# A change to a kernel

A Trainium2 kernel in raw Bass. Each change is traced through the code before it is run; then its result is given, and at the end why.

## The inputs

The reference program's inputs, by name, type and shape:

~~~text
x: float32 [8, 100, 512]
ctx_1024: float32 [8, 722, 512]
mask_BxS2_bk0: bool [8, 722]
L0_ffn_gate: float32 [512, 16]
L0_ffn_W1: float32 [16, 512, 1024]
L0_ffn_b1: float32 [16, 1024]
L0_ffn_W2: float32 [16, 1024, 512]
L0_ffn_b2: float32 [16, 512]
L1_xattn_ln_x_g: float32 [512]
L1_xattn_ln_x_b: float32 [512]
L1_xattn_ln_l_g: float32 [512]
L1_xattn_ln_l_b: float32 [512]
L1_xattn_q_gamma: float32 [64]
L1_xattn_k_gamma: float32 [64]
L1_xattn_W_q: float32 [512, 512]
L1_xattn_W_kv: float32 [512, 1024]
L1_xattn_W_out: float32 [512, 512]
L1_xattn_b_out: float32 [512]
L1_ffn_Wg: float32 [4, 512]
L1_ffn_bg: float32 [4]
L1_ffn_Wi: float32 [2048, 512]
L1_ffn_Wo: float32 [512, 2048]
L1_ffn_A: float32 [4, 4, 512]
L1_ffn_B: float32 [4, 2048, 4]
~~~

## The kernel

This version passes the check below. Parts that the changes do not touch are left out, as marked.

~~~python
import numpy as np
import concourse.bass as bass
from concourse import mybir
from contextlib import ExitStack
FP32 = mybir.dt.float32
BF16 = mybir.dt.bfloat16
I32 = mybir.dt.int32
U32 = mybir.dt.uint32
ALU = mybir.AluOpType
ACT = mybir.ActivationFunctionType
AX = mybir.AxisListType.X
B, S, D = 8, 100, 512
C = 722
P = 128
KD = D // P
# ... lines 16 to 21 left out
NB = P // B
BL = -(-C // NB)
SK = 1
ST = S + SK * (NB - 1)
PAD = ST - S
CP = NB * BL
E_N, H = 16, 1024
HJ = H // P
TOPK = 3
SLOT_TILES = B * S * TOPK // P + E_N
XT = B * S
KC = P
NK = KC + S
NG = 3
# ... lines 36 to 38 left out
def allocator(nc, ctx):
# ... lines 40 to 44 left out
    def sb(name, shape, dt=FP32):
        return ctx.enter_context(nc.sbuf_tensor(name, shape, dt))
    def pb(name, shape):
        n = 1
        for m in shape[1:]:
            n *= m
        bank = ctx.enter_context(nc.psum_tensor(name, [P, 512], FP32))[0:shape[0], 0:n]
        return bank if len(shape) == 2 else bank.rearrange("p (a b) -> p a b", b=shape[2])
    def sem(name):
        used.append(nc.alloc_semaphore(name))
        return used[-1]
    return sb, pb, sem
def make_linker(eng, sem):
    def link(ins):
        sem[1] += 1
        ins.then_inc(sem[0], 1)
        eng.wait_ge(sem[0], sem[1])
    return link
def keep_awake(pe, bank, square, n):
    for i in range(n):
        pe.matmul(bank[:, 0:P], square[:, :], square[:, :], start=True, stop=True)
def distances(nc, io, res):
    ctx = ExitStack()
    with ctx:
        sb, pb, sem = allocator(nc, ctx)
        x_sb, ident = res["x"], res["ident"]
        ones = res["ones"]
# ... lines 72 to 92 left out
        cq_ok, half_ok, cs_ok, aa_mm = sem("cq_ok"), sem("half_a"), sem("cs_a"), sem("aa_mm")
# ... lines 94 to 103 left out
        tot, off = sb("tot_k", [P, CT, B]), sb("off_k", [P, CT + 1, B])
# ... lines 105 to 157 left out
        def _(pool):
# ... lines 159 to 168 left out
            pool.affine_select(out=lower[:, :], in_=lower[:, :], compare_op=ALU.is_gt, fill=0.0, base=0,
                               pattern=[[1, P]], channel_multiplier=-1).then_inc(tri_ok, 1)
# ... lines 171 to 173 left out
            pool.iota(slots_row[:, :], pattern=[[1, KC]], base=0, channel_multiplier=0,
                      allow_small_or_imprecise_dtypes=True).then_inc(slots_set, 1)
# ... lines 176 to 246 left out
        def _(act):
            def keep_T(b):
                act.wait_ge(tp_ok, b + 1)
                act.activation(xlT[:, :, b * S:(b + 1) * S], tp[b % 2][:, :, 0:S], ACT.Copy, scale=-2.0).then_inc(xt_ok, 1)
# ... lines 251 to 329 left out
def warp(nc, io, res):
    ctx = ExitStack()
    with ctx:
        sb, pb, sem = allocator(nc, ctx)
        ctx_rows, fill, ident = res["ctx_rows"], res["fill"], res["ident"]
# ... lines 335 to 339 left out
        NC, NO = 2 * BL + 1, 2 * BL + 2
        code = res["reach_mem"][:, 0:ST * NC // 2 + 1].bitcast(BF16)[:, 0:ST * NC].rearrange("p (s c) -> p s c", c=NC)
# ... lines 342 to 357 left out
        idxf, t128, base = sb("idxf", [P, B]), sb("t128", [P, B]), sb("base_k", [P, B])
# ... lines 359 to 363 left out
        spare = ctx_rows[:, 3 * CT:4 * CT, :]
# ... lines 365 to 451 left out
        def keep_constants(pool):
            pool.iota(where[:, :, 0], pattern=[[0, CT]], base=0, channel_multiplier=1,
                      allow_small_or_imprecise_dtypes=True).then_inc(cs, 1)
            pool.iota(where[:, :, 1], pattern=[[1, CT]], base=0, channel_multiplier=0,
                      allow_small_or_imprecise_dtypes=True).then_inc(cs, 1)
            pool.memset(onesw[:, :], 1.0).then_inc(cs, 1)
            pool.iota(base[:, :], pattern=[[C, B]], base=0, channel_multiplier=0,
                      allow_small_or_imprecise_dtypes=True).then_inc(cs, 1)
# ... lines 460 to 482 left out
        def gather(pool):
            for b in range(B):
                pool.indirect_dma_start(out=kept[:, b, :], out_offset=None, in_=io["ctx"].rearrange("b c d -> (b c) d"),
                                        in_offset=bass.IndirectOffsetOnAxis(ap=res["idx_k"][:, b:b + 1], axis=0)).then_inc(g_in[b], 16)
# ... lines 487 to 517 left out
        def keep_rows_T(act, n):
# ... lines 519 to 521 left out
            for k in range(KD):
                ins = act.activation(lnT[n % 2][:, k, :], turned_x[:, k * P:(k + 1) * P], ACT.Identity,
                                     scale=vec_w[:, 0, k:k + 1], bias=vec_w[:, 1, k:k + 1])
# ... lines 525 to 655 left out
        def _(pool):
# ... lines 657 to 668 left out
            for b in range(B):
                pool.affine_select(out=reach[:, 0, 0:1], in_=reach[:, 0, 0:1], compare_op=ALU.not_equal, fill=0.0, base=-NB * b,
                                   pattern=[[0, 1]], channel_multiplier=1).then_inc(edge_ok, 1)
# ... lines 672 to 677 left out
            for b in range(B):
                pool.affine_select(out=lastrow[:, b:b + 1], in_=lastrow[:, b:b + 1], compare_op=ALU.not_equal, fill=1.0,
                                   base=-(NB * b + NB - 1), pattern=[[0, 1]], channel_multiplier=1).then_inc(edge0, 1)
            pool.memset(code[:, :, 0:1], -1.0).then_inc(const_ok, 1)
# ... lines 682 to 733 left out
        def _(dve):
# ... lines 735 to 754 left out
            dve.tensor_scalar(code[:, q0:q1, NC - 2:0:-2], own_sum[:, :, :], 2.0, -1.0, ALU.mult, ALU.add)
            dve.tensor_scalar(code[:, q0:q1, NC - 3:1:-2], own_sum[:, :, 1:BL], -2.0, -1.0, ALU.mult, ALU.add)
            dve.tensor_scalar(code[:, q0:q1, NC - 1], own_sum[:, :, 0], -1.0, None, ALU.is_gt)
# ... lines 758 to 760 left out
            link(dve.tensor_reduce(seed[:, :], lastrow[:, :], AX, ALU.add))
            r = 2 * (BL - last_rows)
            link(dve.tensor_copy(enter[:, r:r + 1], seed[:, :]))
            for n in range(ST):
# ... lines 765 to 776 left out
                dve.tensor_tensor_scan(walk[:, q, 1:NO], code[:, q, :], enter[:, :], walk[:, q, 0:1],
# ... lines 778 to 780 left out
        ins = dve.bn_stats(stats[:, i, :], src[:, i, :])
    link(ins)
    for i in range(n):
        ins = dve.bn_aggr(mv[:, i, :], stats[:, i, :])
    link(ins)
def route(nc, io, res):
    ctx = ExitStack()
    with ctx:
        sb, pb, sem = allocator(nc, ctx)
        x_sb, ctx_rows, ident, ones = res["x"], res["ctx_rows"], res["ident"], res["ones"]
        NPF = 2
        pathb = res["pathb"]
        pathf = res["cost_mem"][:, B * D:B * D + NPF * CT * S].rearrange("p (t s) -> p t s", s=S)
        gate_w = sb("gate_w", [P, KD, E_N])
# ... lines 795 to 837 stand in the diff
        def store_path(eng, b):
            blocks = bass.AP(tensor=res["path"].tensor, offset=b * CP * ST + ST - S, ap=[[BL * ST - SK, NB], [1, BL * ST - SK]])
            eng.dma_start(blocks, res["path_sb"][b * NB:(b + 1) * NB, :, :].rearrange("p a s -> p (a s)")[:, 0:BL * ST - SK]).then_inc(p_out[b], 16)
        @block.sync
        def _(sp):
# ... lines 843 to 849 left out
            sp.dma_start(gate_w[:, :, :], io["gate"].rearrange("(k p) e -> p k e", p=P)).then_inc(gate_in, 16)
            sp.dma_start(res["W_first"], io["W1"][0].rearrange("(k p) h -> p k h", p=P)).then_inc(res["w1_in"][0], 16)
            sp.dma_start(res["W_second"], io["W2"][0].rearrange("(j p) d -> p j d", p=P)).then_inc(res["w2_in"][0], 16)
            for b in range(B):
                sp.wait_ge(xn_ok, b + 1)
                sp.dma_start(res["sum_d"][b * S:(b + 1) * S, :], x_sb[:, b, :]).then_inc(kept_rows, 16)
                sp.dma_start(res["xn_d"][b * S:(b + 1) * S, :], xn[:, b, :]).then_inc(kept_rows, 16)
            sp.wait_ge(kept_rows, 32 * B)
        @block.gpsimd
# ... lines 859 to 890 stand in the diff
        def _(pe):
            def along_path(b):
                pe.wait_ge(res["rows_in"][b], 32)
                pe.wait_ge(pathf_ok, b + 1)
                if b >= 2:
                    pe.wait_ge(x_ok, b - 1)
                for t in range(CT):
                    r = CR[t]
                    ins = pe.matmul(px[b % 2][:, :], pathf[0:r, b % NPF * CT + t, :], ctx_rows[0:r, b * CT + t, :], start=t == 0, stop=t == CT - 1)
                ins.then_inc(px_ok, 1)
            def turn(b):
# ... lines 902 to 904 left out
                for k in range(KD):
                    ins = pe.transpose(pt[b % 2][:, k, 0:S], xn[:, b, k * P:(k + 1) * P], ident[0:S, 0:S])
                ins.then_inc(pt_ok, 1)
# ... lines 908 to 940 stand in the diff
                store_path(act, b)
            for b in range(B):
                act.wait_ge(var_ok, b + 1)
# ... lines 944 to 953 stand in the diff
                if b >= NPF:
                    dve.wait_ge(px_ok, b - NPF + 1)
                dve.tensor_copy(pathf[:, m:m + CT - 1, :], pathb[:, n:n + CT - 1, :])
                dve.tensor_copy(pathf[0:CR[-1], m + CT - 1, :], pathb[0:CR[-1], n + CT - 1, :]).then_inc(pathf_ok, 1)
            for b in range(NPF):
                widen(b)
            def keep_T(b):
                dve.wait_ge(pt_ok, b + 1)
# ... lines 962 to 967 stand in the diff
                if b + NPF < B:
                    widen(b + NPF)
                dve.wait_ge(x_ok, b + 1)
                link(dve.bn_stats(stats[:, b, :], x_sb[:, b, :]))
                link(dve.bn_aggr(mv[:, b, :], stats[:, b, :]))
                dve.tensor_scalar(rstd[:, b:b + 1], mv[:, b, 1:2], EPS, None, ALU.add).then_inc(var_ok, 1)
                dve.wait_ge(st_ok, b + 1)
                link(dve.reciprocal(rstd[:, b:b + 1], rstd[:, b:b + 1]))
# ... lines 976 to 1041 stand in the diff
    x_sb, ident = res["x"], res["ident"]
    W1 = [res["W_first"], res["shared"][:, 0:KD * H].rearrange("p (k h) -> p k h", h=H)]
    W2 = [res["W_second"], res["shared"][:, KD * H:2 * KD * H].rearrange("p (j d) -> p j d", d=D)]
    b1 = sb("b1", [P, E_N * HJ])
    pieces = res["att"]
    b2 = [pieces[:, 4 + u, :] for u in range(2)]
    xgT, xg = res["tiles"], res["xg_sb"]
    hT = pieces[:, 0:2, :].rearrange("p t d -> p (t d)").rearrange("p (j s) -> p j s", s=P)
    raw, y = pieces[:, 2, :], pieces[:, 3, :]
    from_row, to_row = sb("from_row", [P, 1], I32), sb("to_row", [P, 1], I32)
    NH = 4
    ph = [bank[i][:, 0:P] for i in range(NH)]
    py = bank[4]
    ptx = bank[5:7]
    w1_in, w2_in, xg_in = res["w1_in"], res["w2_in"], res["xg_in"]
# ... lines 1057 to 1061 left out
    first_tile = res["table"]
    def tiles_of(eng, e):
        a = eng.value_load(first_tile[0:1, bass.ds(e, 1)], min_val=0, max_val=SLOT_TILES - 1)
        b = eng.value_load(first_tile[0:1, bass.ds(e + 1, 1)], min_val=1, max_val=SLOT_TILES)
        return a, b
    def expert_sp(sp):
        def bias(e, u):
            sp.dma_start(b2[u][:, :], io["b2"][bass.ds(e, 1), :].broadcast_to([P, D])).then_inc(w2_in[u], 16)
        def load(e, u):
            sp.dma_start(W1[u][:, :, :], io["W1"][bass.ds(e, 1), :, :].rearrange("o (k p) h -> p (o k) h", p=P)).then_inc(w1_in[u], 16)
            sp.dma_start(W2[u][:, :, :], io["W2"][bass.ds(e, 1), :, :].rearrange("o (j p) d -> p (o j) d", p=P)).then_inc(w2_in[u], 16)
# ... lines 1073 to 1078 left out
        sp.dma_start(res["bout"][:, :], io["bout"].rearrange("(o d) -> o d", o=1).broadcast_to([S, D])).then_inc(res["vec_in"], 16)
        with sp.Fori(2, E_N - 1, 2) as e:
            for u in range(2):
                done = sp.value_load(first_tile[0:1, bass.ds(e + (u - 1), 1)], min_val=1, max_val=SLOT_TILES)
                sp.wait_ge(py_rd, done + 1)
                load(e + u, u)
        done = sp.value_load(first_tile[0:1, E_N - 1:E_N], min_val=1, max_val=SLOT_TILES)
# ... lines 1086 to 1094 left out
    def expert_pe(pe):
# ... lines 1096 to 1099 left out
        for i in range(2):
            pe.wait_ge(xg_in[i], 16)
            turn(ptx[i], xg[:, i, :])
        with pe.Fori(0, E_N - 1, 2) as e:
            for u in range(2):
                t0, t1 = tiles_of(pe, e + u)
                with pe.Fori(t0, t1) as w:
                    pe.wait_ge(w1_in[u], 8 * e + 16)
                    pe.wait_ge(xt_ok, w + 1)
                    for j in range(HJ + 2):
                        if j < HJ:
                            pe.wait_ge(relu_ok, 8 * w + j + 1)
                            for k in range(KD):
                                ins = pe.matmul(ph[j % NH][:, :], W1[u][:, k, j * P:(j + 1) * P],
                                                xgT[:, bass.ds(w, 1), k * P:(k + 1) * P].rearrange("p o t -> p (o t)"), start=k == 0, stop=k == KD - 1)
# ... lines 1115 to 1123 left out
                        if j == 4:
                            pe.wait_ge(xg_in[2], 16 * w + 16)
                            pe.wait_ge(xt_ok, w + 2)
                            turn(ptx[0], xg[:, 2, :])
    def expert_act(act):
# ... lines 1129 to 1133 left out
        with act.Fori(0, E_N - 1, 2) as e:
            for u in range(2):
                t0, t1 = tiles_of(act, e + u)
                with act.Fori(t0, t1) as w:
                    for j in range(HJ):
                        act.wait_ge(h_mm, 8 * w + j + 1)
                        act.activation(hT[:, j, :], ph[j % NH][:, :], ACT.Relu,
                                       bias=b1[:, bass.ds((e + u) * HJ + j, 1)]).then_inc(relu_ok, 1)
                        if j == 5:
                            act.wait_ge(xt_mm, w + 3)
                            act.copy(xgT[:, bass.ds(w + 2, 1), :].rearrange("p o t -> p (o t)"), ptx[0][:, :]).then_inc(xt_ok, 1)
    def expert_dve(dve):
# ... lines 1146 to 1148 left out
        dve.tensor_scalar(kb[:, :, 0:KC], res["fill"][:, :, :], -BIG, BIG, ALU.mult, ALU.add)
        dve.memset(kb[:, :, KC:NK], 0.0)
        with dve.Fori(0, E_N - 1, 2) as e:
            for u in range(2):
                t0, t1 = tiles_of(dve, e + u)
                with dve.Fori(t0, t1) as w:
# ... lines 1155 to 1158 left out
                    dve.tensor_tensor(raw[:, :], py[:, :], b2[u][:, :], ALU.add).then_inc(py_rd, 1)
                    dve.wait_ge(py_rd, w + 2)
                    dve.wait_ge(y_free, w + 1)
# ... lines 1162 to 1167 stand in the diff
            pool.tensor_copy(from_row[:, :], res["gidx"][:, bass.ds(w + 3, 1)]).then_inc(from_ok, 1)
            pool.tensor_copy(to_row[:, :], res["oidx"][:, bass.ds(w, 1)]).then_inc(to_ok, 1)
            pool.wait_ge(from_ok, w + 1)
            pool.sem_inc(took, 1)
            pool.indirect_dma_start(out=xg[:, 2, :], out_offset=None, in_=res["xn_d"],
                                    in_offset=bass.IndirectOffsetOnAxis(ap=from_row[:, 0:1], axis=0)).then_inc(xg_in[2], 16)
# ... lines 1174 to 1177 left out
            pool.indirect_dma_start(out=res["sum_d"], out_offset=bass.IndirectOffsetOnAxis(ap=to_row[:, 0:1], axis=0),
                                    in_=y[:, :], in_offset=None, compute_op=ALU.add).then_inc(y_out, 16)
# ... lines 1180 to 1182 left out
def attend(nc, io, res):
    ctx = ExitStack()
    with ctx:
        sb, pb, sem = allocator(nc, ctx)
        x_sb, ident, lat, att = res["x"], res["ident"], res["lat"], res["att"]
# ... lines 1188 to 1194 left out
        lnT, qT = res["xT"], sb("qT", [P, KD, XT])
# ... lines 1196 to 1211 left out
        bank = [pb(f"ba{i}", [P, D]) for i in range(8)]
        turn_b, val_b, qk_b, sum_b = bank[0:2], bank[2:4], bank[4:7], bank[7]
# ... lines 1214 to 1220 left out
        (s_mm, least_ok, exp_ok, p_mm, pv_mm, rt_ok, o_ok, ot_mm, ot_ok, w_mm, out_ok) = (sem(n + "_h") for n in (
# ... lines 1222 to 1244 left out
        def _(sp):
# ... lines 1246 to 1251 left out
            sp.dma_start(res["bgx"][:, 0:E_L], io["bg"].rearrange("(o e) -> o e", o=1).broadcast_to([S, E_L])).then_inc(w_in, 16)
# ... lines 1253 to 1257 left out
        def _(pool):
# ... lines 1259 to 1273 left out
            pool.iota(res["iota_f"][:, :], pattern=[[1, E_L]], base=0, channel_multiplier=0,
                      allow_small_or_imprecise_dtypes=True).then_inc(const0, 1)
# ... lines 1276 to 1287 left out
        def _(pe):
# ... lines 1289 to 1316 left out
            def head_means(j):
# ... lines 1318 to 1322 left out
                pe.matmul(sum_b[:, 0:NH2], mean_of[:, :], sq[j % 2][:, :], start=True, stop=True).then_inc(n_mm, 1)
# ... lines 1324 to 1334 left out
            def probs_T(p):
# ... lines 1336 to 1344 left out
                for j in range(2):
                    pe.wait_ge(exp_ok, 2 * p + j + 1)
# ... lines 1347 to 1399 left out
            def spread_weights(k):
# ... lines 1401 to 1405 left out
                    pe.wait_ge(lt_ok, 1)
                pe.matmul(bank[1 - k][:, 0:NH2], res["ones"][0:S, :], res["wdiag"][k].rearrange("p b s -> p (b s)"), start=True, stop=True).then_inc(wb_mm, 1)
            expert_pe(pe)
# ... lines 1409 to 1417 stand in the diff
            value_rows(1)
            for j in range(2 * NG2):
                group(j)
# ... lines 1421 to 1463 left out
        def _(act):
            def keep_T(b):
                if b == 0:
                    act.wait_ge(res["vec_in"], 48)
                act.wait_ge(t_mm, b + 1)
                for k in range(KD):
                    ins = act.activation(lnT[:, k, b * S:(b + 1) * S], turn_b[b % 2][:, k * P:k * P + S], ACT.Identity,
                                         scale=vec[:, 2, k:k + 1], bias=vec[:, 3, k:k + 1])
                ins.then_inc(ln_ok, 1)
            def keep_values(b):
                act.wait_ge(v_mm, b + 1)
                act.activation(att[0:S, b, :], val_b[b % 2][0:S, :], ACT.Copy).then_inc(v_ok, 1)
# ... lines 1476 to 1483 left out
            def head_roots(j):
# ... lines 1485 to 1487 left out
                act.activation(inv[j % 2][:, :], sum_b[:, 0:NH2], ACT.Sqrt).then_inc(inv_ok, 1)
            def soft(i):
# ... lines 1490 to 1492 left out
                act.activation(pr[i % DEEP][:, 0:NK], sc[i % DEEP], ACT.Exp, bias=least[:, i:i + 1], scale=-1.0,
                               accum_out=total[:, i:i + 1]).then_inc(exp_ok, 1)
            def keep_probs(p):
# ... lines 1496 to 1498 left out
                act.activation(prT[p % 2][:, :, :], bp[p % 2], ACT.Copy).then_inc(pt_ok[1], 1)
            def keep_sums(b):
# ... lines 1501 to 1503 left out
                act.activation(oT[:, :, :], bo[b % 2][:, :].rearrange("p (k s) -> p k s", k=KD)[:, :, 0:S], ACT.Copy).then_inc(ot_ok, 1)
            def keep_x(b, i):
                act.wait_ge(x_mm, b + 1)
                act.wait_ge(v_mm, B)
                act.activation(xT[:, :, b * S:(b + 1) * S], bank[i][:, :].rearrange("p (k s) -> p k s", k=KD)[:, :, 0:S],
                               ACT.Copy).then_inc(xt_ok, 1)
# ... lines 1510 to 1537 left out
            for p in range(PAIRS + PB):
# ... lines 1539 to 1543 left out
                if p == TAIL + 1:
                    act.wait_ge(lt_mm, 1)
                    act.activation(lowT[:, 0:NH2], bank[0][:, 0:NH2], ACT.Copy).then_inc(lt_ok, 1)
                if p == TAIL + 2:
                    act.wait_ge(wb_mm, 2)
                    act.activation(wb[1][:, 0:NH2], bank[0][:, 0:NH2], ACT.Copy).then_inc(wb_ok[1], 1)
# ... lines 1550 to 1666 left out
def full_batches(io, res, sb, sem, bank, spare_cols):
    NT = CT + 1
# ... lines 1669 to 1672 left out
    ident, x_sb = res["ident"], res["x"]
# ... lines 1674 to 1676 left out
    spare = [res["tiles"][:, B + i * NT:B + (i + 1) * NT, :] for i in range(3)]
# ... lines 1678 to 1788 left out
    def full_dve(dve):
# ... lines 1790 to 1794 left out
        def body(b, r):
# ... lines 1796 to 1869 left out
            for h in range(HEADS):
                take()
                for i, bank in enumerate((b0, b1)):
                    dve.tensor_tensor_reduce(out=sc[:, i * HALF:(i + 1) * HALF], in0=bank[0:S, 0:HALF], in1=bias[:, i * HALF:(i + 1) * HALF],
                                             scale=1.0, scalar=3e38, op0=ALU.add, op1=ALU.min, accum_out=low[:, i:i + 1])
# ... lines 1875 to 1926 left out
class head_parts:
    def __init__(self, res):
        self.res = res
        self.sub_ok, self.exp_ok = res["head_sub"], res["head_exp"]
# ... lines 1931 to 1936 left out
        link(dve.tensor_reduce(self.rows("lmax", g), lga, AX, ALU.max))
        dve.tensor_tensor(score, lga, self.wide("lmax", g), ALU.subtract).then_inc(self.sub_ok, 1)
# ... lines 1939 to 1945 left out
        link(dve.tensor_reduce(self.rows("lsum", g), score, AX, ALU.add))
        link(dve.reciprocal(self.rows("lsum", g), self.rows("lsum", g)))
        link(dve.tensor_tensor(score, score, self.wide("lsum", g), ALU.mult))
    def two_best(self, dve, link, g):
        score, top, topi = (self.rows(n, g) for n in ("score", "top", "topi"))
# ... lines 1951 to 1956 left out
    def one_hot(self, dve, link, g):
        topf, hot = self.rows("topf", g), [h[:, g * B // 2:(g + 1) * B // 2, :] for h in self.res["hot"]]
        link(dve.tensor_copy(topf, self.rows("topi", g)))
# ... lines 1960 to 1974 left out
def feed_forward(nc, io, res):
    ctx = ExitStack()
    with ctx:
        sb, pb, sem = allocator(nc, ctx)
        x_sb, ident, ones = res["x"], res["ident"], res["ones"]
# ... lines 1980 to 2039 left out
        def _(pe):
# ... lines 2041 to 2075 left out
            def base(i):
# ... lines 2077 to 2136 left out
        def _(dve):
# ... lines 2138 to 2141 left out
            dve.tensor_scalar(xn[:, LAST % 2, :], x_sb[:, LAST, :], res["mv_f"][:, LAST, 0:1], res["rs"][:, LAST:B], ALU.subtract, ALU.mult).then_inc(xn_ok, 1)
# ... lines 2143 to 2186 left out
def build(nc, io, scratch):
    ctx = ExitStack()
    with ctx:
        sb, pb, sem = allocator(nc, ctx)
        res = dict(scratch)
# ... lines 2192 to 2198 stand in the diff
        res["xg_sb"] = sb("xg_sb", [P, NG, D])
        res["Wmem"] = sb("Wmem", [P, 2 * KD * H])
        res["W_first"] = res["Wmem"][:, 0:KD * H].rearrange("p (k h) -> p k h", h=H)
        res["W_second"] = res["Wmem"][:, KD * H:2 * KD * H].rearrange("p (j d) -> p j d", d=D)
        res["w1_in"], res["w2_in"] = [sem(f"w1_in{u}") for u in range(2)], [sem(f"w2_in{u}") for u in range(2)]
        res["xg_in"] = [sem(f"xg_in{i}") for i in range(NG)]
        res["table"] = sb("table", [S, E_N + 2], I32)
        res["flag"], res["runs"], res["few"] = sb("flags", [P, B + 1], I32), sb("runs_n", [P, B + 1], I32), sb("few", [P, B])
# ... lines 2207 to 2212 left out
        res["dve_chain"] = [sem("dve_chain"), 0]
        res["sel"] = res["Wmem"][:, 0:B * CT * KC // 2].bitcast(BF16).rearrange("p (b t c) -> p b t c", t=CT, c=KC)
        with ExitStack() as rows:
            res["cost_mem"] = rows.enter_context(nc.sbuf_tensor("cost_mem", [P, (BL + 1) * ST], FP32))
            distances(nc, io, res)
            res["reach_mem"] = rows.enter_context(nc.sbuf_tensor("reach_mem", [P, (ST + 1) * (BL + 1)], FP32))
            res["ctx_rows"] = rows.enter_context(nc.sbuf_tensor("ctx_rows", [P, B * CT, D], FP32))
            res["path_sb"] = res["ctx_rows"][:, (B - 1) * CT:B * CT, :].rearrange("p t d -> p (t d)")[:, 0:BL * ST // 2].bitcast(BF16).rearrange("p (a s) -> p a s", s=ST)
            res["pathb"] = res["reach_mem"][:, 0:B * CT * S // 2].bitcast(BF16).rearrange("p (t s) -> p t s", s=S)
            with nc.sbuf_tensor("keysT1", [P, D], FP32) as keysT1:
# ... lines 2223 to 2237 left out
def kernel(**inputs):
# ... lines 2239 to 2243 left out
    ctx_rows = _np.ascontiguousarray(inputs["ctx_1024"])
    arrays = {"x": _np.ascontiguousarray(inputs["x"]), "ctx": ctx_rows,
# ... lines 2246 to 2263 left out
    sc = {"dist": nc.dram_tensor("dist", (8, CP, ST), FP32, kind="Internal").ap(),
          "xn_d": nc.dram_tensor("xn_d", (XT, D), FP32, kind="Internal").ap(),
          "sum_d": nc.dram_tensor("sum_d", (XT + P, D), FP32, kind="Internal").ap(),
          "k_d": nc.dram_tensor("k_d", (8, P, D), FP32, kind="Internal").ap(),
          "v_d": nc.dram_tensor("v_d", (8, P, D), FP32, kind="Internal").ap(),
          "path": nc.dram_tensor("path", (8, CP, ST), BF16, kind="Internal").ap()}
# ... lines 2270 to 2272 left out
~~~

## The check

Each version is built for the chip and then run in the instruction-level simulator with its race detector on. The run must end, and the outputs must be finite and agree with the reference within bounds. A version can fail by a data race, a semaphore race, a deadlock, NaN or inf, wrong values, a read of memory that it has not written, or a refusal by the build. The simulator fills memory that was never written with NaN and refuses most reads of bytes that still belong to an earlier tile. The race detector takes semaphore waits and drains, with what follows from them, as order. Queue order serves between TensorE's matmuls and transposes, except in the row-tile case below; on another engine it does not order a compute instruction's write after an earlier compute instruction's read, whatever the distance. It also counts as data races, when nothing orders them, two engines on one PSUM bank and 32-partition quadrant, reads included; two matmuls from different row tiles of one tiling mode into one bank and quadrant; and two Pool instructions in which different Q7 cores both read or both write the same 16 partitions, the cores being counted from each operand's start partition. A wait on an engine's compute instruction covers its earlier compute instructions. Most reads of SBUF or PSUM bytes last written under another tensor's name are refused, padding included.

## Change 1, to the kernel above

~~~diff
--- before.py
+++ after.py
@@ -795,43 +795,47 @@
         xn = res["cost_mem"][0:S, 0:B * D].rearrange("p (b d) -> p b d", d=D)
         stats, mv, rstd = sb("stats_c", [S, B, 6]), sb("mv_c", [S, B, 2]), sb("rstd_c", [S, B])
         xnT = [res["xg_sb"][:, i, 0:KD * S].rearrange("p (k s) -> p k s", k=KD) for i in range(2)]
-        logit = sb("logit", [S, B, E_N])
-        prob = sb("prob", [S, B, E_N])
-        lmax, lsum = sb("lmax", [S, B]), sb("lsum", [S, B])
-        top = sb("top", [S, B, 8])
-        topi = sb("topi", [S, B, 8], U32)
-        topf = sb("topf", [S, B, 8])
-        tsum = sb("tsum", [S, B])
+        EXTRA = E_N + TOPK
+        MORE_TILES = -(-XT // P) - 1
+        logit, prob = sb("logit", [S, B, EXTRA]), sb("prob", [S, B, EXTRA])
+        lsum, tsum = sb("lsum", [S, B]), sb("tsum", [S, B])
+        share = sb("share", [S, TOPK, B])
+        top, topi = sb("top", [S, B, 8]), sb("topi", [S, B, 8], U32)
         iota_e = sb("iota_e", [S, E_N])
-        hot = [sb(f"hot{k}", [S, B, E_N]) for k in range(TOPK)]
-        chosen = sb("chosen", [S, B, E_N])
-        before = sb("before", [S, S])
-        tot = sb("tot", [S, B, E_N])
-        off = sb("off", [S, B + 1, E_N])
-        ntile, tiles_to, one_e = sb("ntile", [S, E_N]), sb("tiles_to", [S, E_N]), sb("one_e", [S, E_N])
-        slot = sb("slot", [S, B, E_N])
-        picked = sb("picked", [S, B, E_N])
-        slotf = sb("slotf", [S, TOPK, B])
+        hot = sb("hot", [S, TOPK, B, E_N], BF16)
+        chosen, upto, fresh = (sb(n, [S, E_N, B], BF16) for n in ("chosen", "upto", "fresh"))
+        before, all_rows = sb("before", [S, S], BF16), sb("all_rows", [S, S], BF16)
+        limits, beyond = sb("limits", [S, MORE_TILES]), sb("beyond", [S, E_N, MORE_TILES])
+        ntile, tiles_to, one_e = sb("ntile", [S, E_N]), sb("tiles_to", [S, E_N + 1]), sb("one_e", [S, E_N])
+        slot, picked = sb("slot", [S, B, E_N]), sb("picked", [S, TOPK, B * E_N])
         KB, NT = TOPK * B, SLOT_TILES
-        in_tile = res["reach_mem"][0:S, 0:KB * P].rearrange("p (i j) -> p i j", j=P)
-        spare = ctx_rows[0:S, :, :].rearrange("p t d -> p (t d)")
-        over = spare[:, 0:KB * (NT + 1)].rearrange("p (i t) -> p i t", t=NT + 1)
-        of_tile = spare[:, KB * (NT + 1):KB * (4 * NT + 1)].rearrange("p (i c t) -> p i c t", c=3, t=NT)
-        tile0, slot0, token = sb("tile0", [S, NT + 1]), sb("slot0", [S, P]), sb("token", [S, TOPK, B])
-        tnum, within, dump = sb("tnum", [S, KB]), sb("within", [S, KB]), sb("dump", [P, 2])
-        where_to = sb("where_to", [P, NT])
-        ptab = pb("ptab", [P, 3 * NT])
-        over_ok, tile_ok, of_ok, in_ok, tab_mm, idx_ok, kept_rows = (sem(n) for n in (
-            "over_ok", "tile_ok", "of_ok", "in_ok", "tab_mm", "idx_ok", "kept_rows"))
+        slotf = sb("slotf", [S, KB])
+        sloti, tnum = sb("sloti", [S, KB], I32), sb("tnum", [S, KB], I32)
+        within = sb("within", [S, KB], BF16)
+        in_tile = res["reach_mem"][0:S, 0:KB * P // 2].bitcast(BF16).rearrange("p (i j) -> p i j", j=P)
+        spare = ctx_rows[0:S, :, :].rearrange("p t d -> p (t d)")[:, 0:3 * KB * NT].bitcast(BF16)
+        same = spare[:, 0:KB * NT].rearrange("p (i t) -> p i t", t=NT)
+        of_tile = spare[:, KB * NT:3 * KB * NT].rearrange("p (i c t) -> p i c t", c=2, t=NT)
+        of_gate = spare[:, 3 * KB * NT:6 * KB * NT].rearrange("p (i c t) -> p i c t", c=3, t=NT)
+        tile0, slot0 = sb("tile0", [S, NT], BF16), sb("slot0", [S, P], BF16)
+        row1, dump = sb("row1", [S, 1]), sb("dump", [P, 1])
+        gpart = sb("gpart", [S, KB, 3], BF16)
+        grest = sb("grest", [S, KB])
+        code, where_to = sb("code", [P, NT]), sb("where_to", [P, NT])
+        ptab = pb("ptab", [P, 2 * NT])
+        same_ok, row_ok, in_ok, gate_ok, tab_mm, gate_mm, idx_ok, kept_rows, pl_rd = (sem(n) for n in (
+            "same_ok", "row_ok", "in_ok", "gate_ok", "tab_mm", "gate_mm", "idx_ok", "kept_rows", "pl_rd"))
         px_whole = [pb(f"px{i}", [P, D]) for i in range(2)]
         px = [whole[0:S, :] for whole in px_whole]
         pt = [pb(f"pt{i}", [P, KD, P]) for i in range(2)]
-        pl = pb("pl", [S, B, E_N])
-        prank = pb("prank", [S, B * E_N])
-        ptot = pb("ptot", [S, B, E_N])
+        pl = [pb(f"pl{i}", [S, E_N]) for i in range(2)]
+        prank = pb("prank", [S, E_N, B])
+        ptot = pt[0][0:S, 0, 0:E_N]
+        pgate = px_whole[0][:, 0:3 * NT]
         path_in, gate_in = res["path_in"], sem("gate_in")
         pathf_ok, px_ok, x_ok, var_ok, st_ok, xn_ok = (sem(n) for n in ("pathf_ok", "px_ok", "x_ok", "var_c", "st_c", "xn_ok"))
         pt_ok, xnT_ok, pl_ok, sub_ok, exp_ok, cs_ok = (sem(n) for n in ("pt_ok", "xnT_ok", "pl_ok", "sub_ok", "exp_ok", "cs_ok"))
+        NCONST = 10
         cs0, hot_ok, rank_ok = (sem(n) for n in ("cs0", "hot_ok", "rank_ok"))
         block = ctx.enter_context(nc.Block())
         p_out = [sem(f"p_out{b}") for b in range(B)]
@@ -859,32 +863,27 @@
         def _(pool):
             pool.iota(iota_e[:, :], pattern=[[1, E_N]], base=0, channel_multiplier=0,
                       allow_small_or_imprecise_dtypes=True).then_inc(cs_ok, 1)
-            pool.memset(before[:, :], 1.0).then_inc(cs0, 1)
-            pool.wait_ge(cs0, 1)
-            pool.affine_select(out=before[:, :], in_=before[:, :], compare_op=ALU.is_gt, fill=0.0, base=0,
+            pool.memset(before[:, :], 0.0).then_inc(cs0, 1)
+            pool.memset(fresh[:, :, :], 1.0).then_inc(cs0, 1)
+            pool.wait_ge(cs0, 2)
+            pool.memset(fresh[:, :, 0:1], 0.0).then_inc(cs_ok, 1)
+            pool.affine_select(out=before[:, :], in_=before[:, :], compare_op=ALU.is_gt, fill=-1.0, base=0,
                                pattern=[[1, S]], channel_multiplier=-1).then_inc(cs_ok, 1)
-            pool.iota(tile0[:, :], pattern=[[P, NT + 1]], base=0, channel_multiplier=0,
+            pool.memset(all_rows[:, :], 1.0).then_inc(cs_ok, 1)
+            pool.iota(limits[:, :], pattern=[[P, MORE_TILES]], base=P, channel_multiplier=0,
+                      allow_small_or_imprecise_dtypes=True).then_inc(cs_ok, 1)
+            pool.iota(tile0[:, :], pattern=[[1, NT]], base=0, channel_multiplier=0,
                       allow_small_or_imprecise_dtypes=True).then_inc(cs_ok, 1)
             pool.iota(slot0[:, :], pattern=[[1, P]], base=0, channel_multiplier=0,
                       allow_small_or_imprecise_dtypes=True).then_inc(cs_ok, 1)
-            pool.iota(token[:, :, :], pattern=[[0, TOPK], [S, B]], base=0, channel_multiplier=1,
+            pool.iota(row1[:, :], pattern=[[0, 1]], base=1, channel_multiplier=1,
                       allow_small_or_imprecise_dtypes=True).then_inc(cs_ok, 1)
-            pool.iota(dump[:, 0:1], pattern=[[0, 1]], base=XT, channel_multiplier=1,
-                      allow_small_or_imprecise_dtypes=True).then_inc(cs_ok, 1)
-            pool.iota(dump[:, 1:2], pattern=[[0, 1]], base=-XT, channel_multiplier=-1,
+            pool.iota(dump[:, :], pattern=[[0, 1]], base=XT + S + 1, channel_multiplier=1,
                       allow_small_or_imprecise_dtypes=True).then_inc(cs_ok, 1)
             pool.memset(res["gidx"][:, NT:NTB], 0).then_inc(cs_ok, 1)
-            pool.wait_ge(cs_ok, 8)
-            pool.wait_ge(over_ok, 1)
-            pool.tensor_tensor(of_tile[:, :, 0, :], over[:, :, 0:NT], over[:, :, 1:NT + 1], ALU.subtract).then_inc(tile_ok, 1)
-            pool.wait_ge(tile_ok, 1)
-            pool.tensor_tensor(of_tile[:, :, 1, :], of_tile[:, :, 0, :],
-                               token[:, :, :].rearrange("p k b -> p (k b)").unsqueeze(2).broadcast_to([S, KB, NT]), ALU.mult).then_inc(of_ok, 1)
-            pool.tensor_tensor(of_tile[:, :, 2, :], of_tile[:, :, 0, :],
-                               res["gates"][:, :, :].rearrange("p k b -> p (k b)").unsqueeze(2).broadcast_to([S, KB, NT]), ALU.mult).then_inc(of_ok, 1)
             pool.wait_ge(idx_ok, 1)
             pool.wait_ge(kept_rows, 32 * B)
-            for i in range(NG):
+            for i in range(2):
                 pool.indirect_dma_start(out=res["xg_sb"][:, i, :], out_offset=None, in_=res["xn_d"],
                                         in_offset=bass.IndirectOffsetOnAxis(ap=res["gidx"][:, i:i + 1], axis=0)).then_inc(res["xg_in"][i], 16)
         @block.tensor
@@ -908,33 +907,45 @@
             def logits(b):
                 if b == 0:
                     pe.wait_ge(gate_in, 16)
+                if b >= 2:
+                    pe.wait_ge(pl_rd, 2 * b - 2)
                 pe.wait_ge(xnT_ok, b + 1)
                 for k in range(KD):
-                    ins = pe.matmul(pl[:, b, :], xnT[b % 2][:, k, :], gate_w[:, k, :], start=k == 0, stop=k == KD - 1)
+                    ins = pe.matmul(pl[b % 2], xnT[b % 2][:, k, :], gate_w[:, k, :], start=k == 0, stop=k == KD - 1)
                 ins.then_inc(pl_ok, 1)
             pe.wait_ge(p_out[0], 16)
             keep_awake(pe, px_whole[1], ident, 12)
             for n in range(B + 2):
                 if n < B:
                     along_path(n)
+                if n == B:
+                    pe.wait_ge(x_ok, B - 1)
+                    keep_awake(pe, px_whole[0], ident, 8)
                 if 1 <= n <= B:
                     turn(n - 1)
                 if n >= 2:
                     logits(n - 2)
+            pe.wait_ge(x_ok, B)
+            keep_awake(pe, px_whole[1], ident, 3)
             pe.wait_ge(hot_ok, 1)
-            pe.wait_ge(cs_ok, 2)
-            pe.matmul(prank[:, :], before[:, :], chosen[:, :, :].rearrange("p b e -> p (b e)"), start=True, stop=True).then_inc(rank_ok, 1)
-            pe.matmul(ptot[:, :, :].rearrange("p b e -> p (b e)"), ones[0:S, 0:S], chosen[:, :, :].rearrange("p b e -> p (b e)"), start=True, stop=True).then_inc(rank_ok, 1)
-            pe.wait_ge(x_ok, B)
-            pe.wait_ge(over_ok, 1)
-            keep_awake(pe, px_whole[0], ident, 18)
-            pe.wait_ge(of_ok, 2)
+            pe.wait_ge(cs_ok, NCONST)
+            pe.matmul(ptot, all_rows[:, :], upto[:, :, B - 1], start=True, stop=True).then_inc(rank_ok, 1)
+            pe.matmul(prank[:, :, :], before[:, :], chosen[:, :, :], start=True, stop=False)
+            pe.matmul(prank[:, :, :], all_rows[:, :], upto[:, :, :], start=False, stop=True).then_inc(rank_ok, 1)
+            keep_awake(pe, px_whole[1], ident, 10)
+            pe.wait_ge(row_ok, B + 1)
             for i in range(KB):
                 if i % B == 0:
                     pe.wait_ge(in_ok, i // B + 1)
                 ins = pe.matmul(ptab[:, :], in_tile[:, i, :], of_tile[:, i, :, :].rearrange("p c t -> p (c t)"), start=i == 0, stop=i == KB - 1)
             ins.then_inc(tab_mm, 1)
-            keep_awake(pe, px_whole[0], ident, 40)
+            keep_awake(pe, px_whole[1], ident, 10)
+            for i in range(KB):
+                if i % B == 0:
+                    pe.wait_ge(gate_ok, i // B + 1)
+                ins = pe.matmul(pgate, in_tile[:, i, :], of_gate[:, i, :, :].rearrange("p c t -> p (c t)"), start=i == 0, stop=i == KB - 1)
+            ins.then_inc(gate_mm, 1)
+            keep_awake(pe, px_whole[1], ident, 16)
         @block.scalar
         def _(act):
             for b in range(1, B):
@@ -944,10 +955,18 @@
                 act.activation(rstd[:, b:b + 1], rstd[:, b:b + 1], ACT.Sqrt).then_inc(st_ok, 1)
             act.wait_ge(sub_ok, 1)
             act.activation(prob[:, :, :], logit[:, :, :], ACT.Exp).then_inc(exp_ok, 1)
+            act.wait_ge(cs_ok, NCONST)
+            act.wait_ge(same_ok, 1)
+            act.activation(of_tile[:, :, 1, :], same, ACT.Copy, scale=row1[:, 0:1]).then_inc(row_ok, 1)
+            by_batch = same.rearrange("p (k b) t -> p b k t", b=B)
+            batch_of = of_tile.rearrange("p (k b) c t -> p c b k t", b=B)
+            for b in range(B):
+                act.activation(batch_of[:, 0, b, :, :], by_batch[:, b, :, :], ACT.Copy, scale=float(S * (b + 1))).then_inc(row_ok, 1)
         @block.vector
         def _(dve):
             link = make_linker(dve, res["dve_chain"])
             dve.memset(one_e[:, :], 1.0)
+            dve.memset(tiles_to[:, 0:1], 0.0)
             def widen(b):
                 n, m = b * CT, b % NPF * CT
                 dve.wait_ge(path_in[b], 32)
@@ -962,6 +981,18 @@
                 if b >= 2:
                     dve.wait_ge(pl_ok, b - 1)
                 dve.tensor_copy(xnT[b % 2][:, :, :], pt[b % 2][:, :, 0:S]).then_inc(xnT_ok, 1)
+            def best(b):
+                dve.wait_ge(pl_ok, b + 1)
+                link(dve.max(top[:, b, :], pl[b % 2]))
+                dve.max_index(topi[:, b, :], top[:, b, :], pl[b % 2]).then_inc(pl_rd, 1)
+                dve.wait_ge(pl_rd, 2 * b + 1)
+                link(dve.tensor_tensor(hot[:, :, b, :], iota_e[:, :].unsqueeze(1).broadcast_to([S, TOPK, E_N]),
+                                       topi[:, b, 0:TOPK].unsqueeze(2).broadcast_to([S, TOPK, E_N]), ALU.is_equal))
+                link(dve.tensor_tensor(chosen[:, :, b], hot[:, 0, b, :], hot[:, 1, b, :], ALU.add))
+                link(dve.tensor_tensor(chosen[:, :, b], chosen[:, :, b], hot[:, 2, b, :], ALU.add))
+            def below_best(b):
+                dve.tensor_scalar(logit[:, b, 0:E_N], pl[b % 2], top[:, b, 0:1], None, ALU.subtract).then_inc(pl_rd, 1)
+            dve.wait_ge(cs_ok, NCONST)
             for b in range(B):
                 dve.wait_ge(px_ok, b + 1)
                 dve.tensor_tensor(x_sb[:, b, :], x_sb[:, b, :], px[b % 2][:, :], ALU.add).then_inc(x_ok, 1)
@@ -976,66 +1007,64 @@
                 dve.tensor_scalar(xn[:, b, :], x_sb[:, b, :], mv[:, b, 0:1], rstd[:, b:b + 1], ALU.subtract, ALU.mult).then_inc(xn_ok, 1)
                 if b:
                     keep_T(b - 1)
-            keep_T(B - 1)
-            dve.wait_ge(pl_ok, B)
-            link(dve.tensor_reduce(lmax[:, :], pl[:, :, :], AX, ALU.max))
-            dve.tensor_tensor(logit[:, :, :], pl[:, :, :], lmax[:, :].unsqueeze(2).broadcast_to([S, B, E_N]), ALU.subtract).then_inc(sub_ok, 1)
-            dve.wait_ge(exp_ok, 1)
-            link(dve.tensor_reduce(lsum[:, :], prob[:, :, :], AX, ALU.add))
-            link(dve.reciprocal(lsum[:, :], lsum[:, :]))
-            link(dve.tensor_tensor(prob[:, :, :], prob[:, :, :], lsum[:, :].unsqueeze(2).broadcast_to([S, B, E_N]), ALU.mult))
-            for b in range(B):
-                ins = dve.max(top[:, b, :], prob[:, b, :])
-            link(ins)
-            for b in range(B):
-                ins = dve.max_index(topi[:, b, :], top[:, b, :], prob[:, b, :])
-            link(ins)
-            link(dve.tensor_copy(topf[:, :, :], topi[:, :, :]))
-            dve.wait_ge(cs_ok, 2)
-            for k in range(TOPK):
-                ins = dve.tensor_tensor(hot[k][:, :, :], iota_e[:, :].unsqueeze(1).broadcast_to([S, B, E_N]),
-                                        topf[:, :, k:k + 1].broadcast_to([S, B, E_N]), ALU.is_equal)
-            link(ins)
-            link(dve.tensor_tensor(chosen[:, :, :], hot[0][:, :, :], hot[1][:, :, :], ALU.add))
-            ins = dve.tensor_tensor(chosen[:, :, :], chosen[:, :, :], hot[2][:, :, :], ALU.add)
-            ins.then_inc(hot_ok, 1)
-            link(dve.tensor_reduce(tsum[:, :], top[:, :, 0:TOPK], AX, ALU.add))
-            link(dve.tensor_scalar(tsum[:, :], tsum[:, :], 1e-12, None, ALU.max))
-            link(dve.reciprocal(tsum[:, :], tsum[:, :]))
-            for k in range(TOPK):
-                dve.tensor_tensor(res["gates"][:, k, :], top[:, :, k], tsum[:, :], ALU.mult)
+                if b == B - 1:
+                    keep_T(b)
+                if b >= 2:
+                    best(b - 2)
+                    below_best(b - 2)
+            best(B - 2)
+            below_best(B - 2)
+            best(B - 1)
+            dve.tensor_tensor_scan(upto[:, :, :].rearrange("p e b -> p (e b)"), fresh[:, :, :].rearrange("p e b -> p (e b)"),
+                                   chosen[:, :, :].rearrange("p e b -> p (e b)"), 0.0, ALU.mult, ALU.add).then_inc(hot_ok, 1)
+            below_best(B - 1)
+            dve.tensor_tensor(logit[:, :, E_N:EXTRA], top[:, :, 0:TOPK], top[:, :, 0:1].broadcast_to([S, B, TOPK]), ALU.subtract).then_inc(sub_ok, 1)
+            dve.wait_ge(rank_ok, 1)
+            link(dve.tensor_tensor(beyond[:, :, :], ptot.unsqueeze(2).broadcast_to([S, E_N, MORE_TILES]),
+                                   limits[:, :].unsqueeze(1).broadcast_to([S, E_N, MORE_TILES]), ALU.is_gt))
+            link(dve.tensor_reduce(ntile[:, :], beyond[:, :, :], AX, ALU.add))
+            link(dve.tensor_tensor_scan(tiles_to[:, 1:E_N + 1], one_e[:, :], ntile[:, :], 0.0, ALU.add, ALU.add))
             dve.wait_ge(rank_ok, 2)
-            dve.memset(off[:, 0, :], 0.0)
-            link(dve.tensor_copy(tot[:, :, :], ptot[:, :, :]))
-            for b in range(B):
-                link(dve.tensor_tensor(off[:, b + 1, :], off[:, b, :], tot[:, b, :], ALU.add))
-            link(dve.memset(ntile[:, :], 1.0))
-            for m in range(1, -(-XT // P)):
-                link(dve.scalar_tensor_tensor(ntile[:, :], off[:, B, :], float(P * m), ntile[:, :], ALU.is_gt, ALU.add))
-            link(dve.tensor_tensor_scan(tiles_to[:, :], one_e[:, :], ntile[:, :], 0.0, ALU.mult, ALU.add))
-            dve.memset(res["table"][:, 0:1], 0)
-            dve.tensor_copy(res["table"][:, 1:E_N + 1], tiles_to[:, :])
-            link(dve.tensor_tensor(ntile[:, :], tiles_to[:, :], ntile[:, :], ALU.subtract))
-            link(dve.tensor_tensor(slot[:, :, :], prank[:, :].rearrange("p (b e) -> p b e", e=E_N), off[:, 0:B, :], ALU.add))
-            link(dve.scalar_tensor_tensor(slot[:, :, :], ntile[:, :].unsqueeze(1).broadcast_to([S, B, E_N]), float(P), slot[:, :, :], ALU.mult, ALU.add))
-            for k in range(TOPK):
-                link(dve.tensor_tensor(picked[:, :, :], hot[k][:, :, :], slot[:, :, :], ALU.mult))
-                link(dve.tensor_reduce(slotf[:, k, :], picked[:, :, :], AX, ALU.add))
-            sf = slotf[:, :, :].rearrange("p k b -> p (k b)")
-            dve.wait_ge(cs_ok, 8)
-            dve.tensor_tensor(over[:, :, :], sf.unsqueeze(2).broadcast_to([S, KB, NT + 1]),
-                              tile0[:, :].unsqueeze(1).broadcast_to([S, KB, NT + 1]), ALU.is_ge).then_inc(over_ok, 1)
-            dve.wait_ge(over_ok, 1)
-            link(dve.tensor_reduce(tnum[:, :], over[:, :, 1:NT + 1], AX, ALU.add))
-            link(dve.scalar_tensor_tensor(within[:, :], tnum[:, :], -float(P), sf, ALU.mult, ALU.add))
+            link(dve.scalar_tensor_tensor(slot[:, :, :].rearrange("p b e -> p e b"), tiles_to[:, 0:E_N].unsqueeze(2).broadcast_to([S, E_N, B]), float(P),
+                                          prank[:, :, :], ALU.mult, ALU.add))
+            link(dve.tensor_tensor(picked[:, :, :], hot[:, :, :, :].rearrange("p k b e -> p k (b e)"),
+                                   slot[:, :, :].rearrange("p b e -> p (b e)").unsqueeze(1).broadcast_to([S, TOPK, B * E_N]), ALU.mult))
+            link(dve.tensor_reduce(slotf[:, :], picked[:, :, :].rearrange("p k (b e) -> p (k b) e", e=E_N), AX, ALU.add))
+            link(dve.tensor_copy(sloti[:, :], slotf[:, :]))
+            link(dve.tensor_scalar(tnum[:, :], sloti[:, :], 7, None, ALU.logical_shift_right))
+            dve.scalar_tensor_tensor(within[:, :], tnum[:, :], -float(P), slotf[:, :], ALU.mult, ALU.add)
+            dve.tensor_tensor(same, tile0[:, :].unsqueeze(1).broadcast_to([S, KB, NT]),
+                              tnum[:, :].unsqueeze(2).broadcast_to([S, KB, NT]), ALU.is_equal).then_inc(same_ok, 1)
+            dve.wait_ge(same_ok, 1)
             for k in range(TOPK):
                 dve.tensor_tensor(in_tile[:, k * B:(k + 1) * B, :], slot0[:, :].unsqueeze(1).broadcast_to([S, B, P]),
                                   within[:, k * B:(k + 1) * B].unsqueeze(2).broadcast_to([S, B, P]), ALU.is_equal).then_inc(in_ok, 1)
+            dve.tensor_copy(res["table"][:, 0:E_N + 1], tiles_to[:, :])
             dve.wait_ge(tab_mm, 1)
-            dve.tensor_copy(res["gidx"][:, 0:NT], ptab[:, NT:2 * NT])
-            link(dve.tensor_scalar(where_to[:, :], ptab[:, 0:NT], dump[:, 1:2], dump[:, 0:1], ALU.mult, ALU.add))
-            dve.tensor_tensor(res["oidx"][:, 0:NT], where_to[:, :], ptab[:, NT:2 * NT], ALU.add)
-            dve.tensor_copy(res["gate_s"][:, 0:NT], ptab[:, 2 * NT:3 * NT]).then_inc(idx_ok, 1)
+            link(dve.tensor_reduce(code[:, :], ptab[:, :].rearrange("p (c t) -> p t c", t=NT), AX, ALU.add))
+            dve.tensor_scalar(res["gidx"][:, 0:NT], code[:, :], -float(S + 1), 0.0, ALU.add, ALU.max).then_inc(idx_ok, 1)
+            link(dve.tensor_scalar(where_to[:, :], code[:, :], 0.0, dump[:, 0:1], ALU.is_equal, ALU.mult))
+            dve.scalar_tensor_tensor(res["oidx"][:, 0:NT], code[:, :], -float(S + 1), where_to[:, :], ALU.add, ALU.add)
+            dve.wait_ge(exp_ok, 1)
+            link(dve.tensor_reduce(lsum[:, :], prob[:, :, 0:E_N], AX, ALU.add))
+            link(dve.reciprocal(lsum[:, :], lsum[:, :]))
+            link(dve.tensor_tensor(share[:, :, :], prob[:, :, E_N:EXTRA].rearrange("p b k -> p k b"),
+                                   lsum[:, :].unsqueeze(1).broadcast_to([S, TOPK, B]), ALU.mult))
+            link(dve.tensor_reduce(tsum[:, :], share[:, :, :].rearrange("p k b -> p b k"), AX, ALU.add))
+            link(dve.tensor_scalar(tsum[:, :], tsum[:, :], 1e-12, None, ALU.max))
+            link(dve.reciprocal(tsum[:, :], tsum[:, :]))
+            link(dve.tensor_tensor(share[:, :, :], share[:, :, :], tsum[:, :].unsqueeze(1).broadcast_to([S, TOPK, B]), ALU.mult))
+            gate = share[:, :, :].rearrange("p k b -> p (k b)")
+            link(dve.tensor_copy(gpart[:, :, 0], gate))
+            link(dve.tensor_tensor(grest[:, :], gate, gpart[:, :, 0], ALU.subtract))
+            link(dve.tensor_copy(gpart[:, :, 1], grest[:, :]))
+            link(dve.tensor_tensor(gpart[:, :, 2], grest[:, :], gpart[:, :, 1], ALU.subtract))
+            for k in range(TOPK):
+                n = slice(k * B, (k + 1) * B)
+                dve.tensor_tensor(of_gate[:, n, :, :], same[:, n, :].unsqueeze(2).broadcast_to([S, B, 3, NT]),
+                                  gpart[:, n, :].unsqueeze(3).broadcast_to([S, B, 3, NT]), ALU.mult).then_inc(gate_ok, 1)
+            dve.wait_ge(gate_mm, 1)
+            dve.tensor_reduce(res["gate_s"][:, 0:NT], pgate.rearrange("p (c t) -> p t c", t=NT), AX, ALU.add)
 INNER, HEADS, DH = 512, 8, 64
 NKD = C + S
 def expert_parts(io, res, sb, sem, bank):
@@ -1162,6 +1191,8 @@
                     dve.tensor_scalar(y[:, :], raw[:, :], res["gate_s"][:, bass.ds(w, 1)], None, ALU.mult).then_inc(y_ok, 1)
     def expert_pool(pool):
         last = pool.value_load(first_tile[0:1, E_N:E_N + 1], min_val=E_N, max_val=SLOT_TILES)
+        pool.indirect_dma_start(out=xg[:, 2, :], out_offset=None, in_=res["xn_d"],
+                                in_offset=bass.IndirectOffsetOnAxis(ap=res["gidx"][:, 2:3], axis=0)).then_inc(xg_in[2], 16)
         pool.sem_inc(y_free, 1)
         with pool.Fori(0, last) as w:
             pool.wait_ge(xt_mm, w + 3)
@@ -1409,9 +1440,10 @@
             full_pe(pe)
             last = pe.value_load(res["table"][0:1, E_N:E_N + 1], min_val=E_N, max_val=SLOT_TILES)
             pe.wait_ge(y_free, last + 1)
-            keep_awake(pe, sum_b, ident, 20)
+            keep_awake(pe, sum_b, ident, 25)
             turn(0)
             turn(1)
+            keep_awake(pe, sum_b, ident, 6)
             value_rows(0)
             turn(2)
             turn(3)
@@ -2192,7 +2224,6 @@
         res["x"] = sb("x_res", [S, B, D])
         res["ident"] = sb("ident", [P, P])
         res["ones"] = sb("ones", [P, P])
-        res["gates"] = sb("gates", [S, TOPK, B])
         res["gidx"], res["oidx"], res["gate_s"] = sb("gidx", [P, NTB], I32), sb("oidx", [P, NTB], I32), sb("gate_s", [P, NTB])
         res["idx_k"], res["pos"] = sb("idx_k", [P, B], I32), sb("pos_k", [P, CT, B])
         res["fill"] = sb("fill", [S, B, KC], BF16)
~~~

### Trace

**Step 1. The diff, hunk by hunk.**
- 795: route's buffers are redone. `hot`, `chosen`, `upto`, `fresh`, `before`, `all_rows`, `within`, `tile0`, `slot0`, `gpart` are BF16. `in_tile` and `spare` become bf16 views of `reach_mem` and `ctx_rows`. `pl` becomes two banks, `ptot` a piece of `pt[0]`, `pgate` a piece of `px_whole[0]`. New semaphores: `same_ok`, `row_ok`, `gate_ok`, `gate_mm`, `pl_rd`.
- 859 (Pool): constants rebuilt, the table products removed, two gathers instead of three.
- 908 (PE): `pl_rd` waits, new `ptot`/`prank` matmuls, the `ptab` and `pgate` groups, other `keep_awake` calls.
- 944 (ACT): `of_tile` filled by scaled copies.
- 962, 976 (DVE): `best` and `below_best` per batch, a scan, slots, indices first and gates later.
- 1162: gather into `xg[:, 2, :]` in `expert_pool`. 1409: more `keep_awake` on `sum_b`. 2192: `res["gates"]` gone.

**Step 2. PSUM.** Banks: ptab 1, px 2, pt 2, pl 2, prank 1, so 8 of 8. `pgate` is 3*34 = 102 columns and `ptab` 68, each inside one bank.

**Step 3. Constants.** `cs_ok` increments: iota_e, fresh column, before, all_rows, limits, tile0, slot0, row1, dump, gidx: 10 = `NCONST`. `pool.wait_ge(cs0, 2)` orders the two fills before the column memset and the select. `before[p, j]` is 0 for j > p, else -1. BF16 holds 0..33 and 0..127 exactly.

**Step 4. Does the pl_rd handshake hang or race?** Each batch adds two to `pl_rd`. `best(b)` waits 2b+1: 2b earlier ones plus its own `max_index`. `logits(b)` waits 2b-2, which is `below_best(b-2)`, the last reader of that bank.
- DVE trip 2: `keep_T(1)`, then `best(0)` needs pl_ok 1, given by `logits(0)` at PE n=2 after `along_path(2)` (x_ok 1, pathf_ok 3) and `turn(1)`. All precede it on DVE.
- DVE trip 5: `keep_T(4)` wants pl_ok 3, `best(3)` wants pl_ok 4 = `logits(3)`, which wants pl_rd 4, reached in trip 3.
- DVE trip 7: `keep_T(6)`, then `keep_T(7)` needs pt_ok 8 from `turn(7)` at n=8, behind `logits(5)` (pl_rd 8, reached in trip 5). xn_ok 8 is already given. `logits(6)` wants pl_rd 10 (trip 6), `logits(7)` 12 (trip 7).
No cycle, and DVE reads one pl bank while PE writes the other.

**Step 5. keep_awake and reused banks.** `px_whole[0]` at n=8: its last content was batch 6, read by the add that raises x_ok to 7, and `pe.wait_ge(x_ok, B - 1)` is that 7. The new `keep_awake` calls write `px_whole[1]` only after x_ok 8. `pgate` starts after those on the same PE queue, and only `px_whole[1]` is written while DVE reads `pgate`. `ptot` in `pt[0]`: its last reader is `keep_T(6)`, covered by xnT_ok 7. The later `hot_ok` wait also comes after it.

**Step 6. Ranks.** The scan computes fresh*state + chosen, restarting at b=0, values at most 8. prank = total through b minus the count at rows p >= j in b, that is, the earlier batches plus rows before j. The first matmul has start=True and the second start=False over the same elements, with no other group in that bank. `rank_ok` 1 is `ptot` and 2 is `prank`.

`beyond` counts limits 128..768 exceeded. The scan with ADD, ADD gives cumulative (1 + extra), as the old 1-based `ntile` did, and `tiles_to[:, 0]` is the memset zero.

**Step 7. Slots.** slot = 128*start + rank, in fp32. `sloti` is an exact integer copy. The shift by 7 gives the tile; both dtypes are I32, and a raw-bit immediate is what such an operation takes. How the builder encodes the Python `7` is not printed, and the Trainium skill does not say. within = slot - 128*tile lies in 0..127, exact in BF16. Mixed dtypes among inputs (I32 with fp32 or BF16, U32 `topi` with fp32) are converted on read.

**Step 8. Are the bf16 table values exact?** Channel 0 holds 100..800 in steps of 100. Dividing by 4 gives 25..200, within 8 significant bits. Channel 1 holds p+1 <= 100. code = 100(b+1) + p+1 = token + 101, and `-float(S + 1)` removes 101. An empty slot has code 0: gidx 0, oidx -101 + 901 + p = 800+p <= 927, inside the 928 rows of `sum_d`.

**Step 9. Overlays.** `in_tile` uses 1536 words of `reach_mem`, over `pathb`, whose reads were DVE's `widen`, followed by many link waits. `spare` uses 3*24*34 = 2448 words of `ctx_rows`: same 0..816, of_tile ..2448, of_gate ..4896 in bf16, filling it exactly. PE's reads there ended before px_ok 8, which DVE waited for, and ACT inherits that through `same_ok`. `path_sb` starts at tile 42, far off. Every element of both groups is written before use.

**Step 10. ACT.** `row_ok`: 1 + 8 = 9 = `B + 1`. ACT waits `sub_ok` first, given by DVE before `same_ok`, so the order cannot close a cycle with `tab_mm`. `Copy` takes `scale=row1[:, 0:1]`; the ScalarE page allows scale as a per-partition pointer operand.

**Step 11. DVE hazards.** `within` has no link, but `dve.wait_ge(same_ok, 1)` on the following instruction covers it. `topi` is covered by the 2b+1 wait. Each in-place update that the change adds and each gpart piece sits in `link`. No instruction has two PSUM tensors. `of_gate` has three free dims, [8, 3, 34], which fits the 3-D pattern of tensor_tensor. `max` and `max_index` have 16 elements from PSUM.

**Step 12. Gates.** `prob` columns 16..18 are exp(top_k - top_0). share divides by lsum, then by the clamped sum, as before. The three bf16 parts carry about 24 bits, each times 0 or 1, and PSUM adds in fp32. `gate_ok` reaches 3, matching i//B+1.

**Step 13. End of route.** `gate_s` and `oidx` are written after `idx_ok`. Are they ordered with attend's reads? The block's end is likely a full one, which orders them. Pool itself reads only `gidx`, covered by `idx_ok`. `table` precedes `tab_mm`.

**Step 14. The moved gather.** `xg_in[2]` still receives one increment of 16 before the loop. PE's first wait is 16 at w=0, and the next gather waits `xt_mm` 3, after PE's read. Slot 2 is free: route's `xnT` used slots 0 and 1, and the old data had to survive there. Pool's earlier lines in attend are left out.

**Step 15. attend's keep_awake.** The second call writes `sum_b` after the first already did, and the turns use `turn_b`. `head_means` comes later, after `group(j)`.

**Step 16. Space.** The new route buffers sum to less than the old ones, and `gates` is gone. No printed reader of `res["gates"]` remains.

**Step 17. Weighing.** No fault was found. The riskiest new access is `ptot` inside `pt[0]` together with the two-bank `pl`, closed by `pe.wait_ge(hot_ok, 1)` and `pe.wait_ge(pl_rd, 2 * b - 2)`. Residual doubt is on builder rules: the integer shift immediate, the bf16 scan output and the pointer scale on Copy. The forecast is that the version passes.

Verdict before the run: it passes the check (chance of passing: 80 in 100).

### Result

The version passed the check. It also gave the right result on a Trainium2 chip.

## Why change 1 passed

A near version failed with a data race:

~~~text
RaceCondition: Single-core race (core 0)
READ(within) without proper synchronization with prior op WRITE(within) which is DVE instruction #978, but this READ is only synchronized with DVE instructions through #977.
Prior Instruction I-4259 : DVE TensorScalarPtr wait:S[dve_chain]>=95 out=[dt.bfloat16@within_set:[[24, 100], [1, 24]]] in=[dt.int32@tnum_set:[[24, 100], [1, 24]], -128, dt.float32@slotf_set:[[24, 100], [1, 24]]] op0=AluOpType.mult reverse0=False op1=AluOpType.add reverse1=False apply_transpose=False is_tensor_scalar_addr=False is_scalar_tensor_tensor=True is_tensor_tensor_scan=False negate_second_output=False 
[cut]
~~~

From that version to this one:

~~~diff
--- before.py
+++ after.py
@@ -1036,4 +1036,5 @@
             dve.tensor_tensor(same, tile0[:, :].unsqueeze(1).broadcast_to([S, KB, NT]),
                               tnum[:, :].unsqueeze(2).broadcast_to([S, KB, NT]), ALU.is_equal).then_inc(same_ok, 1)
+            dve.wait_ge(same_ok, 1)
             for k in range(TOPK):
                 dve.tensor_tensor(in_tile[:, k * B:(k + 1) * B, :], slot0[:, :].unsqueeze(1).broadcast_to([S, B, P]),
~~~

The easiest place to break is the last index step on VectorE. `dve.scalar_tensor_tensor(within[:, :], tnum[:, :], -float(P), slotf[:, :], ALU.mult, ALU.add)` has neither `link` nor an increment, and the three `in_tile` comparisons read `within`. Between them stands only the write of `same`, which increments `same_ok`. `dve.wait_ge(same_ok, 1)` holds the queue until that later instruction has completed, and by the check's rule a wait on an engine's compute instruction covers its earlier compute instructions, the write of `within` included.

The near version lacks exactly that line. Its message names a READ of `within` against the WRITE by DVE instruction #978 (I-4259, the -128 multiply and add), with synchronization reaching only #977. The increment on `same_ok` was there, but DVE did not wait on it.

The rule comes from the message and the VectorE page, which says that the drain does not make a same-engine read-after-write safe. That page also measures one intervening DVE op as enough to remove the stale read. `same` is such an op, so the near version's harm on a chip is unclear and not run; between two VectorE instructions the detector takes only waits and drains, with what follows from them, as order.

Two of the other new reuses are closed by `pe.wait_ge(pl_rd, 2 * b - 2)` for the two `pl` banks and by `hot_ok` for `ptot` in `pt[0]`.

The trace in hindsight. The forecast was right. Step 11 decided it: it saw that `within` has no link and closed it with the wait on `same_ok`, the very line that the near version lacks. Step 4's counts hold: `logits(5)`, `logits(6)` and `logits(7)` want 8, 10 and 12. Step 7's doubt on the shift immediate, and those on the bf16 scan output and the pointer scale, are settled by the build, the check and the right result on the chip. Step 13 rested on an inference about the block's end, step 14 partly on left-out Pool lines, and step 15 on left-out lines of attend.

To carry over. When a linked chain on VectorE is rewritten so that a result is left without its own increment, find a wait on a later compute instruction of the same engine, or an explicit drain, before the first reader. An increment that the engine never waits for, neither itself nor through another engine that waited for it, orders nothing on that engine.
